# A change to a kernel

A Trainium2 kernel in raw Bass. Each change is traced through the code before it is run; then its result is given, and at the end why.

## The kernel

This version passes the check below. Parts that the changes do not touch are left out, as marked.

~~~python
from contextlib import ExitStack
import numpy as np
import concourse.bass as bass
from concourse import mybir
F32 = mybir.dt.float32
F32R = mybir.dt.float32r
BF16 = mybir.dt.bfloat16
I32 = mybir.dt.int32
ALU = mybir.AluOpType
ACT = mybir.ActivationFunctionType
AX = mybir.AxisListType
P = 128
CH = 512
SCORE_SCALE = 0.125
# ... lines 15 to 18 left out
START = 1
# ... lines 20 to 25 left out
def layernorm_and_weights(nc, x, qweights, scales, lora_a, lora_b, xnt, wt):
    n_layers, _, D = qweights.shape
    R = lora_a.shape[1]
    n_chunks = x.shape[0]
    halves = D // P
    groups = D // 16
    with ExitStack() as ctx:
        def sb(name, shape, dt=F32):
            return ctx.enter_context(nc.sbuf_tensor(name, shape, dt))
        sems = []
        def sem(name):
            sems.append(ctx.enter_context(nc.semaphore(name)))
            return sems[-1]
        ident = sb("a_ident", [P, P])
        minus_half = sb("a_minus_half", [P, 4])
# ... lines 41 to 48 left out
        x_in = sb("a_x_in", [P, 2, 4, D])
        stats = sb("a_stats", [P, 2, 4, 6])
        mv = sb("a_mv", [P, 2, 4, 2])
        wait_here = sb("a_wait_here", [P, 1])
        var_eps = sb("a_var_eps", [P, 2, 4])
        rstd = sb("a_rstd", [P, 2, 4])
        xn = sb("a_xn", [P, 2, 4, D])
        xt = sb("a_xt", [P, 2, halves, CH])
        ps_w = ctx.enter_context(nc.psum_tensor("a_ps_w", [P, 2, halves * D], F32))
        ps_b = ctx.enter_context(nc.psum_tensor("a_ps_b", [P, CH], F32))
        ps_x = ctx.enter_context(nc.psum_tensor("a_ps_x", [P, 2, halves, CH], F32))
        ident_zero = sem("a_ident_zero")
        ident_ready = sem("a_ident_ready")
        w_loaded = sem("a_w_loaded")
# ... lines 63 to 69 left out
        x_loaded = [sem(f"a_x_loaded{b}") for b in range(2)]
        stats_done = sem("a_stats_done")
        mv_done = sem("a_mv_done")
        var_done = sem("a_var_done")
        rstd_done = sem("a_rstd_done")
# ... lines 75 to 79 left out
        with nc.Block() as block:
# ... lines 81 to 143 left out
            def _(pe):
                pe.wait_ge(ident_ready, START + 1)
                def turn_lora_b(l):
                    if l >= 1:
                        pe.wait_ge(lbt_ready, START + l)
                    for h in range(halves):
                        mm = pe.matmul(ps_b[0:R, h * P:(h + 1) * P], lb_in[:, l, h, :], ident[:, :],
# ... lines 151 to 155 left out
                for l in range(n_layers):
# ... lines 157 to 166 left out
                    for s in range(halves):
                        mm = pe.matmul(ps_w[:, l % 2, s * D:(s + 1) * D], la_in[:, l, s * P:(s + 1) * P],
                                       lbt[:, l % 2], start=False, stop=True, skip_group_check=True)
                    mm.then_inc(w_summed, 1)
                with pe.Fori(0, n_chunks // 2) as i:
                    for b in range(2):
                        pe.wait_ge(xn_done, START + 2 * i + b + 1)
                        pe.wait_ge(xt_ready, START + 2 * i)
                        for s in range(halves):
                            for t in range(4):
                                mm = pe.transpose(ps_x[:, b, s, t * P:(t + 1) * P],
# ... lines 178 to 180 left out
            def _(act):
                def take_lora_b(l):
# ... lines 183 to 185 left out
                    nc.scalar.copy(lbt[:, l % 2], ps_b[0:R, 0:D]).then_inc(lbt_ready, 1)
                take_lora_b(0)
                for l in range(n_layers):
# ... lines 189 to 191 left out
                    nc.scalar.copy(w_t[:, l], ps_w[:, l % 2]).then_inc(wt_ready, 1)
                with act.Fori(0, n_chunks // 2) as i:
                    for b in range(2):
                        act.wait_ge(x_turned, START + 2 * i + b + 1)
                        act.wait_ge(xt_stored[b], START + 16 * i)
                        nc.scalar.copy(xt[:, b], ps_x[:, b]).then_inc(xt_ready, 1)
# ... lines 198 to 251 left out
def attention(nc, xnt, w_qkv, b_qkv, parts, max_kept, kept, inverses, ot):
    n_chunks, _, halves, _ = xnt.shape
    n_b = n_chunks // 4
    n_pairs = w_qkv[0].shape[0] // 2
    N = n_b * n_pairs
    S = 4 * CH
    with ExitStack() as ctx:
        def sb(name, shape, dt=F32):
            return ctx.enter_context(nc.sbuf_tensor(name, shape, dt))
        sems = []
        def sem(name):
            sems.append(ctx.enter_context(nc.semaphore(name)))
            return sems[-1]
        ident = sb("ident", [P, P])
# ... lines 266 to 273 left out
        bias = sb("bias", [P, 3])
# ... lines 275 to 303 left out
        scale = sb("scale", [P, 2, CH])
        o_out = sb("o_out", [P, 2, CH])
        ps_s = ctx.enter_context(nc.psum_tensor("ps_s", [P, 2, 2 * CH], F32))
        ps_bg = ctx.enter_context(nc.psum_tensor("ps_bg", [P, 2, CH], F32))
        ps_o = ctx.enter_context(nc.psum_tensor("ps_o", [P, CH], F32))
        ps_fin = ctx.enter_context(nc.psum_tensor("ps_fin", [P, CH], F32))
# ... lines 310 to 314 left out
        w_loaded = sem("w_loaded")
# ... lines 316 to 360 left out
        with nc.Block() as block:
            @block.sync
            def _(sp):
                def load_weights(j):
                    sp.wait_ge(proj_read, START + NPROJ * j)
                    pair = j % n_pairs
                    for m in range(3):
                        for s in range(halves):
                            sp.dma_start(w_in[:, s, m, :].rearrange("p (n h) -> p n h", n=2),
                                         w_qkv[m].rearrange("(a n) (s p) h -> a s p n h", n=2, p=P)[pair, s]
                                         ).then_inc(w_loaded, 16)
                        sp.dma_start(bias[:, m:m + 1],
                                     b_qkv[m].rearrange("(a n) (h o) -> a (n h) o", n=2, o=1)[pair]
                                     ).then_inc(w_loaded, 16)
                def load_x(batch, c):
                    sp.wait_ge(proj_done, START + NPROJ * n_pairs * batch)
# ... lines 377 to 383 left out
                def install(j, c):
# ... lines 385 to 387 left out
                    for dst, src in ((qq[:, :, cols(c)], of[0:2].rearrange("z p h t -> (z p) h t")),
                                     (kk[0:64, :, cols(c)], of[2]), (kk[64:128, :, cols(c)], of[2]),
                                     (qm[0:64, :, cols(c)], of[0]), (kl[0:64, :, cols(c)], of[3])):
                        sp.dma_start(dst.bitcast(F32), src).then_inc(stack_in[c], 16)
# ... lines 392 to 427 left out
                def spread_inverse(i, c):
# ... lines 429 to 431 left out
                    for h in range(2):
                        sp.dma_start(scale[64 * h:64 * h + 64, c % 2, :],
                                     inverses[c % 2, h:h + 1].to_broadcast([64, CH])).then_inc(scale_in[c % 2], 16)
                def store_heads(i, c):
                    sp.wait_ge(o_ready, START + nth(i, c) + 1)
                    sp.dma_start(ot[i // n_pairs, i % n_pairs, 3 - c], o_out[:, c % 2]).then_inc(o_stored[c % 2], 16)
# ... lines 438 to 451 left out
                for i in range(N):
                    more = i + 1 < N
# ... lines 454 to 467 left out
                    if more:
# ... lines 469 to 472 left out
                    if more:
                        keep_split(i + 1, 1)
                        keep_split(i + 1, 0)
                    if i + 2 < N:
                        load_weights(i + 2)
                        if (i + 2) % n_pairs == 0:
                            for c in PROJ_CHUNKS:
                                load_x((i + 2) // n_pairs, c)
                    spread_masked(i, 1)
                    if more:
# ... lines 483 to 486 left out
                    if more:
# ... lines 488 to 490 left out
                    if more:
                        install_max(i + 1, 3)
                    spread_masked(i, 0)
                    if more:
# ... lines 495 to 498 left out
                    if more:
# ... lines 500 to 502 left out
                    if more:
# ... lines 504 to 506 left out
                    if more:
# ... lines 508 to 510 left out
                    if more:
# ... lines 512 to 523 left out
            def _(pool):
                g = nc.gpsimd
                for tile in (ident, ident_bf, never_above, mask_q):
                    g.memset(tile[:, :], 0.0).then_inc(zeroed, 1)
                pool.wait_ge(zeroed, START + 4)
                for tile in (ident, ident_bf):
# ... lines 530 to 543 left out
                for i in range(N):
                    n = 0
                    for t in range(LAST_TILE[1] + 1):
# ... lines 547 to 555 left out
                        if t == FIRST_TILE[group]:
# ... lines 557 to 560 left out
                            for h in range(2):
                                pr = probs[h][:, probs_slot(i, t)]
                                g.tensor_tensor(acc[h][:, group % 2, :], pr[:, 0:CH], pr[:, CH:2 * CH], ALU.add).then_inc(added, 1)
                            n += 2
                            continue
                        for kb, q0, w, at in tile:
                            for h in range(2):
                                pool.wait_ge(added, START + POOL_OPS * i + n - 1)
                                g.tensor_tensor(acc[h][:, group % 2, q0:q0 + w], acc[h][:, group % 2, q0:q0 + w],
                                                probs[h][:, probs_slot(i, t), at:at + w], ALU.add).then_inc(added, 1)
                                n += 1
            @block.tensor
            def _(pe):
                def project(j, u):
                    c, m = PROJ_CHUNKS[u // 3], u % 3
                    if u == 0:
                        pe.wait_ge(w_loaded, START + 144 * (j + 1))
                        pe.wait_ge(max_read, START + NMAX * j)
                    if m == 0:
                        pe.wait_ge(xs_loaded[c], START + 16 * (j // n_pairs + 1))
                    if u >= 2:
                        pe.wait_ge(proj_read, START + NPROJ * j + u - 1)
                    for s in range(halves):
                        mm = pe.matmul(ps_bg[:, u % 2, :], w_in[:, s, m, :], xs[:, c, s, :],
                                       start=(s == 0), stop=(s == halves - 1))
                    mm.then_inc(proj_done, 1)
# ... lines 587 to 596 left out
                def turn_max(j, c, before):
                    pe.wait_ge(max_ready, START + 4 * j + (3 - c) + 1)
                    pe.wait_ge(fin_read, START + before)
                    pe.matmul(ps_fin[0:8, 0:P], neg_max[:, c, :], ident[:, :],
                              start=True, stop=True).then_inc(fin_written, 1)
                def turn_values(c, before):
                    pe.wait_ge(fin_read, START + before)
                    for r in range(4):
                        mm = pe.transpose(ps_fin[:, r * P:(r + 1) * P], vt[:, CH * c + r * P:CH * c + (r + 1) * P],
                                          ident[:, :])
                    mm.then_inc(fin_written, 1)
                def denominators(i, group, before):
                    pe.wait_ge(fin_read, START + before)
                    if group:
                        pe.wait_ge(added, START + POOL_OPS * i + pool_ops_before(LAST_TILE[group] + 1))
                        for h in range(2):
                            mm = pe.matmul(ps_fin[64 * h:64 * h + 64, :], ones64[:, :], acc[h][:, group % 2, :],
                                           start=True, stop=True, skip_group_check=True)
                    else:
                        for t in range(FIRST_TILE[0], NT):
                            for kb, q0, w, at in TILES[t][1]:
                                for h in range(2):
                                    mm = pe.matmul(ps_fin[64 * h:64 * h + 64, q0:q0 + w], ones64[:, :],
                                                   probs[h][:, probs_slot(i, t), at:at + w],
                                                   start=(kb == 0), stop=(kb == 3), skip_group_check=True)
                    mm.then_inc(fin_written, 1)
# ... lines 623 to 632 left out
                def scores(t, h, n):
# ... lines 634 to 638 left out
                    pe.matmul(out, kk[:, h, kb * P:(kb + 1) * P], qq[:, h, q], start=True, stop=False,
                              skip_group_check=True)
                    mm = pe.matmul(out, kl[:, h, kb * P:(kb + 1) * P], qm[:, h, q], start=False,
                                   stop=not diagonal, skip_group_check=True)
                    if diagonal:
                        mm = pe.matmul(ps_s[:, h, at:at + P], ident_bf[:, :], never_above[:, :], start=False,
                                       stop=True, skip_group_check=True)
                    if n == 1:
                        mm.then_inc(s_ready, 1)
                def weighted(i, t, n):
# ... lines 649 to 656 left out
                    for h in range(2):
                        mm = pe.matmul(ps_o[64 * h:64 * h + 64, q0:q0 + w], v[:, kb, 64 * h:64 * h + 64],
                                       probs[h][:, probs_slot(i, t), at:at + w], start=first, stop=last,
                                       skip_group_check=True)
                    if n == 1:
                        mm.then_inc(pv_done, 1)
# ... lines 663 to 709 left out
            def _(act):
                def high(j, u):
# ... lines 712 to 718 left out
                    nc.scalar.activation(split[k % 2][:, 2 * m, :], ps_bg[:, u % 2, :], ACT.Identity,
                                         bias=bias[:, m:m + 1]).then_inc(hi_ready, 1)
                def evacuate(j, kind, c, written):
                    act.wait_ge(fin_written, START + written)
                    if kind == "vt":
                        nc.scalar.copy(v[:, 4 * c:4 * c + 4, :].rearrange("p b h -> p (b h)"), ps_fin[:, :]
                                       ).then_inc(fin_read, 1)
                    elif kind == "mt":
                        act.wait_ge(row_kept, START + 64 * j)
                        nc.scalar.copy(m_row[:, c, :], ps_fin[0:8, 0:P]).then_inc(fin_read, 1)
                        masked_weight(j, c, written)
                    else:
                        act.wait_ge(den_sq_in, START + 32 * nth(j, c))
                        nc.scalar.copy(den_rows[:, :], ps_fin[:, :]).then_inc(fin_read, 1)
                def masked_weight(j, c, written):
                    act.wait_ge(fin_read, START + written)
                    act.wait_ge(e_kept, START + 64 * j)
                    nc.scalar.activation(e8[:, c, :], m_row[:, c, :].bitcast(F32), ACT.Relu,
                                         scale=-SCORE_SCALE).then_inc(above_ready, 1)
                    act.wait_ge(above_ready, START + nth(j, c) + 1)
                    nc.scalar.activation(e8[:, c, :], e8[:, c, :], ACT.Exp, bias=masked_bias[32:40, 0:1],
                                         scale=-1.0).then_inc(e_ready, 1)
                act.wait_ge(w_loaded, START + 144)
# ... lines 742 to 746 left out
                for i in range(N):
                    for t in range(NT):
                        group, tile = TILES[t]
                        width = tile[1][3] + tile[1][2]
                        for h in range(2):
# ... lines 752 to 759 left out
                            nc.scalar.activation(probs[h][:, probs_slot(i, t), 0:width], ps_s[:, h, 0:width], ACT.Exp,
                                                 scale=SCORE_SCALE).then_inc(p_ready, 1)
# ... lines 762 to 772 left out
            def _(dve):
                e = nc.vector
                def low(j, u):
                    c, m = PROJ_CHUNKS[u // 3], u % 3
                    if m == 2:
                        dve.wait_ge(proj_done, START + NPROJ * j + u + 1)
                        e.tensor_scalar(vt[:, cols(c)], ps_bg[:, u % 2, :], bias[:, 2:3], None,
                                        ALU.add).then_inc(proj_read, 1)
# ... lines 781 to 783 left out
                    e.scalar_tensor_tensor(part[:, 2 * m + 1, :], ps_bg[:, u % 2, :], bias[:, m:m + 1],
                                           part[:, 2 * m, :].bitcast(F32), ALU.add, ALU.subtract
# ... lines 786 to 792 left out
                def take_max(j, n):
# ... lines 794 to 798 left out
                    if u == qb // 4:
                        e.tensor_tensor_reduce(junk[:, n % 2, 0:w], ps_bg[:, n % 2, 0:w], mask_q[:, CH - w:CH], 1.0,
                                               3 * NEVER, ALU.add, ALU.max, to).then_inc(max_read, 1)
# ... lines 802 to 809 left out
                def scan(j, c):
                    e.tensor_tensor_scan(out=v_sum[:, cols(c)], data0=ones_row[:, :], data1=vt[:, cols(c)],
                                         initial=0.0, op0=ALU.mult, op1=ALU.add).then_inc(sums_ready, 1)
# ... lines 813 to 815 left out
                    e.tensor_tensor(v_tail[:, c:c + 1], v_tail[:, c + 1:c + 2], v_sum[:, CH * c + CH - 1:CH * c + CH],
                                    ALU.add).then_inc(tail_ready, 1)
# ... lines 818 to 831 left out
                def invert(i, group):
# ... lines 833 to 836 left out
                    e.tensor_tensor(total[:, :, :], den_sq[:, :, :], masked_den[:, i % 2, group], ALU.add
# ... lines 838 to 841 left out
                def normalise(i, group):
# ... lines 843 to 846 left out
                    e.tensor_tensor(o_out[:, group % 2, :], num[:, group % 2, :], scale[:, group % 2, :], ALU.mult
# ... lines 848 to 863 left out
                dve.wait_ge(w_loaded, START + 144)
# ... lines 865 to 879 left out
                                masked_part(i, g)
                            if n == 6 * (LAST_TILE[g] + 1):
                                take_numerator(i, g)
                        for u in range(NPROJ):
                            if PROJ_SLOT[u] == n and i + 1 < N:
                                low(i + 1, u)
                        for u in range(NMAX):
                            if MAX_AT[u] == n and i + 1 < N:
                                take_max(i + 1, u)
                        for k, (kind, c, at) in enumerate(FIN):
                            if at == n and kind == "vt" and values_pair(i, kind, c) < N:
                                scan(values_pair(i, kind, c), c)
                        for g in GROUPS:
                            if n == INVERT_SLOT[g]:
                                invert(i, g)
                            if n == NORMAL_SLOT[g]:
                                normalise(i, g)
# ... lines 897 to 908 stand in the diff
        sems = []
        def sem(name):
            sems.append(ctx.enter_context(nc.semaphore(name)))
            return sems[-1]
        ident = sb("c_ident", [P, P])
        minus_half = sb("c_minus_half", [P, 4])
        wo = sb("c_wo", [P, n_pairs, D])
        w = sb("c_w", [P, 2 * n_blk, halves, D])
        b_out_row = sb("c_b_out_row", [P, D])
        b1_row = sb("c_b1_row", [P, n_blk, D])
# ... lines 919 to 962 stand in the diff
            loads.append((b1_row[:, k, :], biases[2 * k:2 * k + 1, :].to_broadcast([P, D])))
            for s in range(halves):
                half = slice(s * P, (s + 1) * P)
                loads.append((b2[:, k, s:s + 1], biases[2 * k + 1:2 * k + 2, half].rearrange("o p -> p o")))
                loads.append((ga[:, k, s:s + 1], gamma[k:k + 1, half].rearrange("o p -> p o")))
                loads.append((be[:, k, s:s + 1], beta[k:k + 1, half].rearrange("o p -> p o")))
        start_counts(nc, sems)
# ... lines 970 to 996 stand in the diff
                nc.gpsimd.memset(minus_half[:, :], -0.5).then_inc(zeroed, 1)
                pool.wait_ge(zeroed, START + 2)
# ... lines 999 to 1092 stand in the diff
                    e.memset(wait_here[:, :], 0.0)
                    for t in range(4):
# ... lines 1095 to 1136 stand in the diff
    n_heads, _, H = w_key.shape
    n_chunks = B * S // CH
    halves = D // P
    n_pairs = n_heads // 2
    xnt = nc.dram_tensor("xn_turned", [n_chunks, P, halves, CH], F32).ap()
    wt = nc.dram_tensor("weights_turned", [qweights.shape[0], P, halves, D], F32).ap()
    ot = nc.dram_tensor("heads_turned", [B, n_pairs, 4, P, CH], F32).ap()
    x = residual.rearrange("b (c t p) d -> (b c) p t d", c=S // CH, p=P)
    y = out.rearrange("b (c t p) d -> (b c) p t d", c=S // CH, p=P)
    layernorm_and_weights(nc, x, qweights, scales, lora_a, lora_b, xnt, wt)
    parts = nc.dram_tensor("high_and_low", [2, 4, 4, P // 2, 2, CH], F32).ap()
    max_kept = nc.dram_tensor("maxima", [2, 4, 8, P], F32).ap()
    kept = nc.dram_tensor("masked_weights", [2, 4, 8, P], F32).ap()
    inverses = nc.dram_tensor("inverse_sums", [2, 2, CH], F32).ap()
    attention(nc, xnt, [w_query, w_key, w_values], [b_query, b_key, b_values], parts, max_kept, kept,
              inverses, ot)
    feed_forward(nc, x, ot, wt, w_output.rearrange("n h e -> (n h) e"), b_output, biases, ln_gamma, ln_beta, y)
_INS = ["L0_attn_residual", "L0_attn_W_key", "L0_attn_W_query", "L0_attn_W_values", "L0_attn_W_output",
# ... lines 1155 to 1171 left out
~~~

## The check

Each version is built for the chip and then run in the instruction-level simulator with its race detector on. The run must end, and the outputs must be finite and agree with the reference within bounds. A version can fail by a data race, a semaphore race, a deadlock, NaN or inf, wrong values, a read of memory that it has not written, or a refusal by the build. The simulator fills memory that was never written with NaN and refuses most reads of bytes that still belong to an earlier tile. The race detector takes semaphore waits and drains, with what follows from them, as order. Queue order serves between TensorE's matmuls and transposes, except in the row-tile case below; on another engine it does not order a compute instruction's write after an earlier compute instruction's read, whatever the distance. It also counts as data races, when nothing orders them, two engines on one PSUM bank and 32-partition quadrant, reads included; two matmuls from different row tiles of one tiling mode into one bank and quadrant; and two Pool instructions in which different Q7 cores both read or both write the same 16 partitions, the cores being counted from each operand's start partition. A wait on an engine's compute instruction covers its earlier compute instructions. Most reads of SBUF or PSUM bytes last written under another tensor's name are refused, padding included.

## Change 1, to the kernel above

~~~diff
--- before.py
+++ after.py
@@ -897,12 +897,14 @@
                 normalise(N - 1, 1)
                 invert(N - 1, 0)
                 normalise(N - 1, 0)
+LANES = 4
 def feed_forward(nc, x, ot, wt, w_out, b_out, biases, gamma, beta, out):
     n_chunks = x.shape[0]
     D = w_out.shape[1]
     halves = D // P
     n_pairs = w_out.shape[0] // P
     n_blk = gamma.shape[0]
+    n_rounds = n_chunks // 2
     with ExitStack() as ctx:
         def sb(name, shape, dt=F32):
             return ctx.enter_context(nc.sbuf_tensor(name, shape, dt))
@@ -919,44 +921,42 @@
         b2 = sb("c_b2", [P, n_blk, halves])
         ga = sb("c_ga", [P, n_blk, halves])
         be = sb("c_be", [P, n_blk, halves])
-        o_in = [sb(f"c_o_in{L}", [P, n_pairs, CH]) for L in range(2)]
-        x_in = [sb(f"c_x_in{L}", [P, 4, D]) for L in range(2)]
-        xb = [sb(f"c_xb{L}", [P, 4, D]) for L in range(2)]
-        x1 = [sb(f"c_x1{L}", [P, 4, D]) for L in range(2)]
-        y = [sb(f"c_y{L}", [P, 4, D]) for L in range(2)]
-        z = [sb(f"c_z{L}", [P, 4, D]) for L in range(2)]
-        ht = [sb(f"c_ht{L}", [P, halves, CH]) for L in range(2)]
-        yt = [sb(f"c_yt{L}", [P, halves, CH]) for L in range(2)]
-        fin = [sb(f"c_fin{L}", [P, 4, D]) for L in range(2)]
-        stats = [sb(f"c_stats{L}", [P, 4, 6]) for L in range(2)]
-        mv = [sb(f"c_mv{L}", [P, 4, 2]) for L in range(2)]
-        var_eps = [sb(f"c_var{L}", [P, 4]) for L in range(2)]
-        rstd = [sb(f"c_rstd{L}", [P, 4]) for L in range(2)]
-        ps_y = [ctx.enter_context(nc.psum_tensor(f"c_ps_y{L}", [P, 4, D], F32)) for L in range(2)]
-        ps_t = [ctx.enter_context(nc.psum_tensor(f"c_ps_t{L}", [P, halves, CH], F32)) for L in range(2)]
+        o_in = [sb(f"c_o_in{b}", [P, n_pairs, CH]) for b in range(2)]
+        x_in = [sb(f"c_x_in{b}", [P, 4, D]) for b in range(2)]
+        x1 = [sb(f"c_x1{L}", [P, 4, D]) for L in range(LANES)]
+        y = [sb(f"c_y{L}", [P, 4, D]) for L in range(LANES)]
+        z = [sb(f"c_z{L}", [P, 4, D]) for L in range(LANES)]
+        ht = [sb(f"c_ht{L}", [P, halves, CH]) for L in range(LANES)]
+        yt = [sb(f"c_yt{L}", [P, halves, CH]) for L in range(LANES)]
+        stats = [sb(f"c_stats{L}", [P, 4, 6]) for L in range(LANES)]
+        mv = [sb(f"c_mv{L}", [P, 4, 2]) for L in range(LANES)]
+        var_eps = [sb(f"c_var{L}", [P, 4]) for L in range(LANES)]
+        rstd = [sb(f"c_rstd{L}", [P, 4]) for L in range(LANES)]
+        ps = [ctx.enter_context(nc.psum_tensor(f"c_ps{L}", [P, 2, CH], F32)) for L in range(LANES)]
+        ps_y = [ps[L][:, :, :].rearrange("p b (t d) -> p (b t) d", d=D) for L in range(LANES)]
         wait_here = sb("c_wait_here", [P, 1])
         zeroed = sem("c_zeroed")
         ident_ready = sem("c_ident_ready")
+        wo_loaded = sem("c_wo_loaded")
         w_loaded = sem("c_w_loaded")
-        o_loaded = [sem(f"c_o_loaded{L}") for L in range(2)]
-        x_loaded = [sem(f"c_x_loaded{L}") for L in range(2)]
-        xb_ready = [sem(f"c_xb_ready{L}") for L in range(2)]
-        y_summed = [sem(f"c_y_summed{L}") for L in range(2)]
-        y_taken = [sem(f"c_y_taken{L}") for L in range(2)]
-        stats_done = [sem(f"c_stats_done{L}") for L in range(2)]
-        mv_done = [sem(f"c_mv_done{L}") for L in range(2)]
-        var_done = [sem(f"c_var_done{L}") for L in range(2)]
-        rstd_done = [sem(f"c_rstd_done{L}") for L in range(2)]
-        z_ready = [sem(f"c_z_ready{L}") for L in range(2)]
-        z_turned = [sem(f"c_z_turned{L}") for L in range(2)]
-        t_taken = [sem(f"c_t_taken{L}") for L in range(2)]
-        h_summed = [sem(f"c_h_summed{L}") for L in range(2)]
-        h_ready = [sem(f"c_h_ready{L}") for L in range(2)]
-        stored = [sem(f"c_stored{L}") for L in range(2)]
+        o_loaded = [sem(f"c_o_loaded{b}") for b in range(2)]
+        x_loaded = [sem(f"c_x_loaded{b}") for b in range(2)]
+        xb_ready = [sem(f"c_xb_ready{b}") for b in range(2)]
+        y_summed = [sem(f"c_y_summed{L}") for L in range(LANES)]
+        y_taken = [sem(f"c_y_taken{L}") for L in range(LANES)]
+        stats_done = [sem(f"c_stats_done{L}") for L in range(LANES)]
+        mv_done = [sem(f"c_mv_done{L}") for L in range(LANES)]
+        var_done = [sem(f"c_var_done{L}") for L in range(LANES)]
+        rstd_done = [sem(f"c_rstd_done{L}") for L in range(LANES)]
+        z_ready = [sem(f"c_z_ready{L}") for L in range(LANES)]
+        z_turned = [sem(f"c_z_turned{L}") for L in range(LANES)]
+        t_taken = [sem(f"c_t_taken{L}") for L in range(LANES)]
+        h_summed = [sem(f"c_h_summed{L}") for L in range(LANES)]
+        h_ready = [sem(f"c_h_ready{L}") for L in range(LANES)]
+        stored = [sem(f"c_stored{L}") for L in range(LANES)]
         YS = 2 + n_blk
         ZS = 1 + n_blk
-        loads = [(wo[:, :, :], w_out.rearrange("(a p) d -> p a d", p=P)),
-                 (b_out_row[:, :], b_out.rearrange("(o d) -> o d", o=1).to_broadcast([P, D]))]
+        loads = [(b_out_row[:, :], b_out.rearrange("(o d) -> o d", o=1).to_broadcast([P, D]))]
         for l in range(2 * n_blk):
             loads.append((w[:, l], wt[l]))
         for k in range(n_blk):
@@ -970,27 +970,34 @@
         with nc.Block() as block:
             @block.sync
             def _(sp):
+                def load(g):
+                    b = g % 2
+                    if g >= 2:
+                        sp.wait_ge(y_summed[(g - 2) % LANES], START + YS * ((g - 2) // LANES) + 1)
+                    sp.dma_start(o_in[b][:, :, :], ot.rearrange("b a c p t -> b c p a t")[g // 4, 3 - g % 4]
+                                 ).then_inc(o_loaded[b], 16)
+                    if g >= 2:
+                        sp.wait_ge(y_taken[(g - 2) % LANES], START + YS * ((g - 2) // LANES) + 1)
+                    sp.dma_start(x_in[b][:, :, :], x[g]).then_inc(x_loaded[b], 16)
+                def store(g):
+                    L = g % LANES
+                    sp.wait_ge(y_taken[L], START + YS * (g // LANES) + YS)
+                    sp.dma_start(out[g], y[L][:, :, :]).then_inc(stored[L], 16)
+                sp.dma_start(wo[:, :, :], w_out.rearrange("(a p) d -> p a d", p=P)).then_inc(wo_loaded, 16)
+                load(0)
+                load(1)
                 for dst, src in loads:
                     sp.dma_start(dst, src).then_inc(w_loaded, 16)
-                def load(i, L):
-                    g = (2 * i + L) % n_chunks
-                    sp.dma_start(o_in[L][:, :, :], ot.rearrange("b a c p t -> b c p a t")[g // 4, 3 - g % 4]
-                                 ).then_inc(o_loaded[L], 16)
-                    sp.dma_start(x_in[L][:, :, :], x[g]).then_inc(x_loaded[L], 16)
-                for L in range(2):
-                    load(0, L)
-                with sp.Fori(0, n_chunks // 2) as i:
-                    for L in range(2):
-                        sp.wait_ge(xb_ready[L], START + i + 1)
-                        sp.wait_ge(y_summed[L], START + YS * i + 1)
-                        load(i + 1, L)
-                    for L in range(2):
-                        sp.wait_ge(y_taken[L], START + YS * i + YS)
-                        sp.dma_start(out[2 * i + L], fin[L][:, :, :]).then_inc(stored[L], 16)
-                for L in range(2):
-                    sp.wait_ge(stored[L], START + 16 * (n_chunks // 2))
-                    sp.wait_ge(o_loaded[L], START + 16 * (n_chunks // 2 + 1))
-                    sp.wait_ge(x_loaded[L], START + 16 * (n_chunks // 2 + 1))
+                load(2)
+                load(3)
+                for i in range(n_rounds):
+                    for g in (2 * i + 4, 2 * i + 5):
+                        if g < n_chunks:
+                            load(g)
+                    store(2 * i)
+                    store(2 * i + 1)
+                for L in range(LANES):
+                    sp.wait_ge(stored[L], START + 16 * (n_chunks // LANES))
             @block.gpsimd
             def _(pool):
                 nc.gpsimd.memset(ident[:, :], 0.0).then_inc(zeroed, 1)
@@ -999,94 +1006,149 @@
                 nc.gpsimd.affine_select(out=ident[:, :], in_=ident[:, :], compare_op=ALU.not_equal, fill=1.0,
                                         base=0, pattern=[[-1, P]], channel_multiplier=1).then_inc(ident_ready, 1)
                 pool.wait_ge(w_loaded, START + 16 * len(loads))
-                with pool.Fori(0, n_chunks // 2) as i:
-                    for L in range(2):
-                        pool.wait_ge(x_loaded[L], START + 16 * i + 16)
-                        pool.wait_ge(y_taken[L], START + YS * i)
-                        nc.gpsimd.tensor_tensor(xb[L][:, :, :], x_in[L][:, :, :],
-                                                b_out_row[:, :].unsqueeze(1).to_broadcast([P, 4, D]),
-                                                ALU.add).then_inc(xb_ready[L], 1)
-                    for k in range(ZS):
-                        for L in range(2):
-                            pool.wait_ge(var_done[L], START + ZS * i + k + 1)
-                            nc.gpsimd.tensor_tensor(rstd[L][:, :], var_eps[L][:, :], minus_half[:, :],
-                                                    ALU.pow).then_inc(rstd_done[L], 1)
+                def add_bias(g):
+                    b = g % 2
+                    pool.wait_ge(x_loaded[b], START + 16 * (g // 2 + 1))
+                    nc.gpsimd.tensor_tensor(x_in[b][:, :, :], x_in[b][:, :, :],
+                                            b_out_row[:, :].unsqueeze(1).to_broadcast([P, 4, D]),
+                                            ALU.add).then_inc(xb_ready[b], 1)
+                def invert_root(g, k):
+                    L = g % LANES
+                    n = ZS * (g // LANES) + k
+                    pool.wait_ge(var_done[L], START + n + 1)
+                    nc.gpsimd.tensor_tensor(rstd[L][:, :], var_eps[L][:, :], minus_half[:, :],
+                                            ALU.pow).then_inc(rstd_done[L], 1)
+                for g in range(2):
+                    add_bias(g)
+                for g in range(2):
+                    invert_root(g, 0)
+                for i in range(n_rounds):
+                    more = i + 1 < n_rounds
+                    for k in range(n_blk):
+                        if more and k > 0:
+                            add_bias(2 * i + 1 + k)
+                        for g in (2 * i, 2 * i + 1):
+                            invert_root(g, k + 1)
+                        if more and k != 1:
+                            invert_root(2 * i + 2 + k // 2, 0)
             @block.tensor
             def _(pe):
                 pe.wait_ge(ident_ready, START + 1)
-                pe.wait_ge(w_loaded, START + 16 * len(loads))
-                def turn_z(i, k, L):
-                    pe.wait_ge(z_ready[L], START + ZS * i + k + 1)
-                    pe.wait_ge(h_ready[L], START + n_blk * i + max(k - 1, 0))
+                def heads_out(g, quarters):
+                    L, b = g % LANES, g % 2
+                    if 0 in quarters:
+                        pe.wait_ge(o_loaded[b], START + 16 * (g // 2 + 1))
+                        pe.wait_ge(y_taken[L], START + YS * (g // LANES))
+                    for t in quarters:
+                        for a in range(n_pairs):
+                            mm = pe.matmul(ps_y[L][:, t, :], o_in[b][:, a, t * P:(t + 1) * P], wo[:, a, :],
+                                           start=(a == 0 and t % 2 == 0), stop=(a == n_pairs - 1),
+                                           skip_group_check=True)
+                    if 3 in quarters:
+                        mm.then_inc(y_summed[L], 1)
+                def turn_z(g, k):
+                    L = g % LANES
+                    pe.wait_ge(z_ready[L], START + ZS * (g // LANES) + k + 1)
                     for s in range(halves):
                         for t in range(4):
-                            mm = pe.transpose(ps_t[L][:, s, t * P:(t + 1) * P], z[L][:, t, s * P:(s + 1) * P],
+                            mm = pe.transpose(ps[L][:, s, t * P:(t + 1) * P], z[L][:, t, s * P:(s + 1) * P],
                                               ident[:, :])
                     mm.then_inc(z_turned[L], 1)
-                with pe.Fori(0, n_chunks // 2) as i:
-                    for L in range(2):
-                        pe.wait_ge(o_loaded[L], START + 16 * i + 16)
-                        pe.wait_ge(y_taken[L], START + YS * i)
-                        for t in range(4):
-                            for a in range(n_pairs):
-                                mm = pe.matmul(ps_y[L][:, t, :], o_in[L][:, a, t * P:(t + 1) * P], wo[:, a, :],
-                                               start=(a == 0 and t % 2 == 0), stop=(a == n_pairs - 1),
-                                               skip_group_check=True)
-                        mm.then_inc(y_summed[L], 1)
-                    for L in range(2):
-                        turn_z(i, 0, L)
-                    for k in range(n_blk):
-                        for L in range(2):
-                            if k == 0:
-                                pe.wait_ge(t_taken[L], START + ZS * i + 1)
-                            else:
-                                pe.wait_ge(h_ready[L], START + n_blk * i + k)
-                            pe.wait_ge(y_taken[L], START + YS * i + 1 + k)
-                            for t in range(4):
-                                for s in range(halves):
-                                    mm = pe.matmul(ps_y[L][:, t, :], ht[L][:, s, t * P:(t + 1) * P], w[:, 2 * k, s, :],
-                                                   start=(s == 0 and t % 2 == 0), stop=(s == halves - 1),
-                                                   skip_group_check=True)
-                            mm.then_inc(y_summed[L], 1)
-                        for L in range(2):
-                            turn_z(i, k + 1, L)
-                        for L in range(2):
-                            pe.wait_ge(t_taken[L], START + ZS * i + k + 2)
-                            for s in range(halves):
-                                for r in range(halves):
-                                    mm = pe.matmul(ps_t[L][:, s, :], w[:, 2 * k + 1, r, s * P:(s + 1) * P], yt[L][:, r, :],
-                                                   start=(r == 0), stop=(r == halves - 1))
-                            mm.then_inc(h_summed[L], 1)
-                    for L in range(2):
-                        pe.wait_ge(h_ready[L], START + n_blk * i + n_blk)
-                        for t in range(4):
-                            for s in range(halves):
-                                mm = pe.transpose(ps_y[L][:, t, s * P:(s + 1) * P], ht[L][:, s, t * P:(t + 1) * P],
-                                                  ident[:, :])
-                        mm.then_inc(y_summed[L], 1)
+                def first_linear(g, k):
+                    L = g % LANES
+                    if k == 0:
+                        pe.wait_ge(t_taken[L], START + ZS * (g // LANES) + 1)
+                    else:
+                        pe.wait_ge(h_ready[L], START + n_blk * (g // LANES) + k)
+                    for t in range(4):
+                        for s in range(halves):
+                            mm = pe.matmul(ps_y[L][:, t, :], ht[L][:, s, t * P:(t + 1) * P], w[:, 2 * k, s, :],
+                                           start=(s == 0 and t % 2 == 0), stop=(s == halves - 1),
+                                           skip_group_check=True)
+                    mm.then_inc(y_summed[L], 1)
+                def second_linear(g, k):
+                    L = g % LANES
+                    pe.wait_ge(t_taken[L], START + ZS * (g // LANES) + k + 2)
+                    for s in range(halves):
+                        for r in range(halves):
+                            mm = pe.matmul(ps[L][:, s, :], w[:, 2 * k + 1, r, s * P:(s + 1) * P], yt[L][:, r, :],
+                                           start=(r == 0), stop=(r == halves - 1))
+                    mm.then_inc(h_summed[L], 1)
+                def turn_back(g):
+                    L = g % LANES
+                    pe.wait_ge(h_ready[L], START + n_blk * (g // LANES) + n_blk)
+                    for t in range(4):
+                        for s in range(halves):
+                            mm = pe.transpose(ps_y[L][:, t, s * P:(s + 1) * P], ht[L][:, s, t * P:(t + 1) * P],
+                                              ident[:, :])
+                    mm.then_inc(y_summed[L], 1)
+                pe.wait_ge(wo_loaded, START + 16)
+                heads_out(0, range(4))
+                heads_out(1, range(4))
+                pe.wait_ge(w_loaded, START + 16 * len(loads))
+                for i in range(n_rounds):
+                    a, b = 2 * i, 2 * i + 1
+                    c, d = 2 * i + 2, 2 * i + 3
+                    more = c < n_chunks
+                    turn_z(a, 0)
+                    turn_z(b, 0)
+                    if more:
+                        heads_out(c, (0, 1))
+                    first_linear(a, 0)
+                    first_linear(b, 0)
+                    if more:
+                        heads_out(c, (2, 3))
+                    turn_z(a, 1)
+                    turn_z(b, 1)
+                    second_linear(a, 0)
+                    second_linear(b, 0)
+                    first_linear(a, 1)
+                    first_linear(b, 1)
+                    if more:
+                        heads_out(d, (0, 1))
+                    turn_z(a, 2)
+                    turn_z(b, 2)
+                    second_linear(a, 1)
+                    second_linear(b, 1)
+                    first_linear(a, 2)
+                    first_linear(b, 2)
+                    if more:
+                        heads_out(d, (2, 3))
+                    turn_z(a, 3)
+                    turn_z(b, 3)
+                    second_linear(a, 2)
+                    second_linear(b, 2)
+                    turn_back(a)
+                    turn_back(b)
             @block.scalar
             def _(act):
                 act.wait_ge(w_loaded, START + 16 * len(loads))
-                with act.Fori(0, n_chunks // 2) as i:
-                    for L in range(2):
-                        act.wait_ge(z_turned[L], START + ZS * i + 1)
-                        act.wait_ge(y_summed[L], START + YS * i)
-                        nc.scalar.copy(ht[L][:, :, :], ps_t[L][:, :, :]).then_inc(t_taken[L], 1)
+                def take_first(g):
+                    L = g % LANES
+                    act.wait_ge(z_turned[L], START + ZS * (g // LANES) + 1)
+                    act.wait_ge(y_summed[L], START + YS * (g // LANES))
+                    nc.scalar.copy(ht[L][:, :, :], ps[L][:, :, :]).then_inc(t_taken[L], 1)
+                def gelu(g, k):
+                    L = g % LANES
+                    act.wait_ge(z_turned[L], START + ZS * (g // LANES) + k + 2)
+                    act.wait_ge(h_summed[L], START + n_blk * (g // LANES) + k)
+                    for s in range(halves):
+                        a = nc.scalar.activation(yt[L][:, s, :], ps[L][:, s, :], ACT.Gelu,
+                                                 bias=be[:, k, s:s + 1], scale=ga[:, k, s:s + 1])
+                    a.then_inc(t_taken[L], 1)
+                for i in range(n_rounds):
+                    take_first(2 * i)
+                    take_first(2 * i + 1)
                     for k in range(n_blk):
-                        for L in range(2):
-                            act.wait_ge(z_turned[L], START + ZS * i + k + 2)
-                            act.wait_ge(h_summed[L], START + n_blk * i + k)
-                            for s in range(halves):
-                                a = nc.scalar.activation(yt[L][:, s, :], ps_t[L][:, s, :], ACT.Gelu,
-                                                         bias=be[:, k, s:s + 1], scale=ga[:, k, s:s + 1])
-                            a.then_inc(t_taken[L], 1)
+                        gelu(2 * i, k)
+                        gelu(2 * i + 1, k)
             @block.vector
             def _(dve):
                 e = nc.vector
-                dve.wait_ge(w_loaded, START + 16 * len(loads))
-                def normalised(i, k, L, src):
-                    n = ZS * i + k
-                    dve.wait_ge(y_taken[L], START + YS * i + k + 1)
+                def normalised(g, k, src):
+                    L = g % LANES
+                    n = ZS * (g // LANES) + k
+                    dve.wait_ge(y_taken[L], START + YS * (g // LANES) + k + 1)
                     for t in range(4):
                         e.bn_stats(stats[L][:, t, :], src[:, t, :]).then_inc(stats_done[L], 1)
                     dve.wait_ge(stats_done[L], START + 4 * n + 4)
@@ -1095,42 +1157,65 @@
                         e.bn_aggr(mv[L][:, t, :], stats[L][:, t, :]).then_inc(mv_done[L], 1)
                     dve.wait_ge(mv_done[L], START + 4 * n + 4)
                     e.tensor_scalar(var_eps[L][:, :], mv[L][:, :, 1], LN_EPS, None, ALU.add).then_inc(var_done[L], 1)
-                def scaled(i, k, L, src):
-                    n = ZS * i + k
+                def scaled(g, k, src):
+                    L = g % LANES
+                    n = ZS * (g // LANES) + k
                     dve.wait_ge(rstd_done[L], START + n + 1)
                     dve.wait_ge(z_turned[L], START + n)
                     for t in range(4):
                         a = e.tensor_scalar(z[L][:, t, :], src[:, t, :], mv[L][:, t, 0:1], rstd[L][:, t:t + 1],
                                             ALU.subtract, ALU.mult)
                     a.then_inc(z_ready[L], 1)
-                with dve.Fori(0, n_chunks // 2) as i:
-                    for L in range(2):
-                        dve.wait_ge(y_summed[L], START + YS * i + 1)
-                        dve.wait_ge(xb_ready[L], START + i + 1)
-                        e.tensor_tensor(x1[L][:, :, :], ps_y[L][:, :, :], xb[L][:, :, :], ALU.add).then_inc(y_taken[L], 1)
-                        normalised(i, 0, L, x1[L])
-                    for L in range(2):
-                        scaled(i, 0, L, x1[L])
+                def take_heads(g):
+                    L, b = g % LANES, g % 2
+                    dve.wait_ge(y_summed[L], START + YS * (g // LANES) + 1)
+                    dve.wait_ge(xb_ready[b], START + g // 2 + 1)
+                    e.tensor_tensor(x1[L][:, :, :], ps_y[L], x_in[b][:, :, :], ALU.add).then_inc(y_taken[L], 1)
+                    normalised(g, 0, x1[L])
+                def take_first(g, k):
+                    L = g % LANES
+                    dve.wait_ge(y_summed[L], START + YS * (g // LANES) + 2 + k)
+                    if k == 0:
+                        dve.wait_ge(stored[L], START + 16 * (g // LANES))
+                    e.tensor_tensor(y[L][:, :, :], ps_y[L], b1_row[:, k, :].unsqueeze(1).to_broadcast([P, 4, D]),
+                                    ALU.add).then_inc(y_taken[L], 1)
+                    normalised(g, k + 1, y[L])
+                def take_second(g, k):
+                    L = g % LANES
+                    dve.wait_ge(h_summed[L], START + n_blk * (g // LANES) + k + 1)
+                    for s in range(halves):
+                        a = e.scalar_tensor_tensor(ht[L][:, s, :], ps[L][:, s, :], b2[:, k, s:s + 1],
+                                                   ht[L][:, s, :], ALU.add, ALU.add)
+                    a.then_inc(h_ready[L], 1)
+                def finish(g):
+                    L = g % LANES
+                    dve.wait_ge(y_summed[L], START + YS * (g // LANES) + YS)
+                    dve.wait_ge(z_ready[L], START + ZS * (g // LANES) + ZS)
+                    e.tensor_tensor(y[L][:, :, :], ps_y[L], x1[L][:, :, :], ALU.add).then_inc(y_taken[L], 1)
+                take_heads(0)
+                take_heads(1)
+                scaled(0, 0, x1[0])
+                scaled(1, 0, x1[1])
+                dve.wait_ge(w_loaded, START + 16 * len(loads))
+                for i in range(n_rounds):
+                    a, b = 2 * i, 2 * i + 1
+                    c, d = 2 * i + 2, 2 * i + 3
+                    more = c < n_chunks
                     for k in range(n_blk):
-                        for L in range(2):
-                            dve.wait_ge(y_summed[L], START + YS * i + 2 + k)
-                            e.tensor_tensor(y[L][:, :, :], ps_y[L][:, :, :],
-                                            b1_row[:, k, :].unsqueeze(1).to_broadcast([P, 4, D]),
-                                            ALU.add).then_inc(y_taken[L], 1)
-                            normalised(i, k + 1, L, y[L])
-                        for L in range(2):
-                            scaled(i, k + 1, L, y[L])
-                        for L in range(2):
-                            dve.wait_ge(h_summed[L], START + n_blk * i + k + 1)
-                            for s in range(halves):
-                                a = e.scalar_tensor_tensor(ht[L][:, s, :], ps_t[L][:, s, :], b2[:, k, s:s + 1],
-                                                           ht[L][:, s, :], ALU.add, ALU.add)
-                            a.then_inc(h_ready[L], 1)
-                    for L in range(2):
-                        dve.wait_ge(y_summed[L], START + YS * i + YS)
-                        dve.wait_ge(stored[L], START + 16 * i)
-                        e.tensor_tensor(fin[L][:, :, :], ps_y[L][:, :, :], x1[L][:, :, :], ALU.add
-                                        ).then_inc(y_taken[L], 1)
+                        take_first(a, k)
+                        take_first(b, k)
+                        scaled(a, k + 1, y[a % LANES])
+                        scaled(b, k + 1, y[b % LANES])
+                        if more and k == 0:
+                            take_heads(c)
+                            scaled(c, 0, x1[c % LANES])
+                        if more and k == 2:
+                            take_heads(d)
+                            scaled(d, 0, x1[d % LANES])
+                        take_second(a, k)
+                        take_second(b, k)
+                    finish(a)
+                    finish(b)
 def program(nc, residual, w_key, w_query, w_values, w_output, b_key, b_query, b_values, b_output,
             qweights, scales, biases, lora_a, lora_b, ln_gamma, ln_beta, out):
     B, S, D = residual.shape
~~~

### Trace

1. The diff in order.
   - `LANES = 4` and `n_rounds = n_chunks // 2` are new.
   - Tiles: `x1,y,z,ht,yt,stats,mv,var_eps,rstd` go to four lanes; `xb` and `fin` go away; `o_in`, `x_in` stay at two. `ps_y`/`ps_t` become one `ps[L]` of two banks with a view `ps_y[L]`.
   - Semaphores: `wo_loaded` is new; most others go to four; `o_loaded,x_loaded,xb_ready` stay per parity. `wo` leaves `loads`.
   - SP: `load(g)`, `store(g)`, unrolled rounds.
   - Pool: `add_bias(g)` in place on `x_in`, `invert_root(g, k)`, new order.
   - PE: functions per chunk, `heads_out` in halves.
   - ACT: per chunk.
   - DVE: `take_heads`, `take_first`, `take_second`, `finish`, where `finish` now writes `y`.

2. Sizes. `turn_z(a, 3)` and `first_linear(a, 2)` imply n_blk = 3, so YS = 5 and ZS = 4. `b2[:, k, s:s+1]` with two `turn_z` halves, and two t per bank in `ps_y`, fit D = 256, halves = 2. PSUM: 4 lanes x 2 banks = 8 banks, the whole of PSUM. SBUF: five 4 KiB tiles x 4 lanes = 80 KiB, plus `x_in` 8, `w` 12 and a few more, far below 208 KiB. The view `"p b (t d) -> p (b t) d"` merges contiguous dims. Space closes.

3. Does sharing `ps[L]` between the two old tensors race? For chunk g, r = g // 4:
   - `heads_out` waits `y_taken[L]` at START + 5r, so the lane's previous `finish` has read.
   - `turn_z(g, 0)` waits `z_ready`, which follows the `take_heads` read on DVE.
   - `first_linear(g, 0)` waits `t_taken` START + 4r + 1, after the ACT copy.
   - `turn_z(g, k+1)` waits `z_ready`, after `take_first` read the banks.
   - `second_linear` waits `t_taken` START + 4r + k + 2, after Gelu.
   - the next `first_linear`, or `turn_back`, waits `h_ready`, after `take_second`.
   Each handover has its wait, which is what the Trainium skill's PSUM page asks for per bank and quadrant. Closed.

4. Do the accumulation bits survive the halves of `heads_out`? t = 0, a = 0 clears bank 0 of the lane, and t = 1 overwrites on clear bits; t = 2 does the same in bank 1. What PE issues between the halves goes to other lanes' banks. Closed by `start=(a == 0 and t % 2 == 0)`.

5. Reuse of SBUF tiles.
   - `y[L]`: `take_first` at k = 0 waits `stored[L]` START + 16r; for k > 0 its `y_summed` follows `turn_z(g, k)`, which waited for `scaled`. `finish` waits `z_ready` START + 4r + 4.
   - `x1[L]`: rewritten after `y_summed`, itself after `y_taken` of the old `finish`.
   - `mv`, `stats`: `normalised` waits `y_taken` of an instruction issued after the old `scaled`.
   - `ht`: ACT waits `y_summed` START + 5r, after `turn_back`.
   - `yt`: Gelu waits `h_summed` START + 3r + k.
   - `x_in[b]`: `load(g)` waits `y_taken` of chunk g - 2.
   No open conflict.

6. SP order. It issues `wo`, `load(0)`, `load(1)`, all `loads`, then `load(2)`. For `x_in[0]`, `load(2)` waits `y_taken[0]` >= START + 1. That needs `take_heads(0)`, which needs `xb_ready[0]` >= START + 1. Pool waits `w_loaded` first, and those DMAs are already issued. So `load(2)` and `load(3)` complete, and `x_loaded[0]` reaches START + 32. Next `load(4)` waits `y_summed[2]` START + 1 and then `y_taken[2]` START + 1, the latter from `take_heads(2)`. This is fine if `take_heads(2)` runs.

7. Pool by hand. The prelude runs `add_bias(0)`, `add_bias(1)`, `invert_root(0, 0)`, `invert_root(1, 0)`. Now `xb_ready[0]` = START + 1 and `xb_ready[1]` = START + 1. Round i = 0, `more` true (`attention` takes four chunks per batch, so n_chunks >= 4):
   - k = 0: `if more and k > 0` is false, so no `add_bias`. `invert_root(0, 1)`, `invert_root(1, 1)`. Then `if more and k != 1` is true: `invert_root(2*i + 2 + 0, 0)` = `invert_root(2, 0)`, which waits `var_done[2]` >= START + 1.
   - k = 1: `add_bias(2*i + 1 + 1)` = `add_bias(2)`.
   So the bias of chunk 2 comes after the root of chunk 2 on the Pool queue.

8. Who raises `var_done[2]`? To START + 1, only `normalised(2, 0, x1[2])`, inside `take_heads(2)`. DVE, round 0, k = 0: `take_first(0, 0)`, `take_first(1, 0)`, `scaled(0, 1)`, `scaled(1, 1)`, `take_heads(2)`. The last has `dve.wait_ge(xb_ready[b], START + g // 2 + 1)` with b = 0, g = 2: START + 2. `xb_ready[0]` is raised only by `add_bias` of even chunks, and stands at START + 1. Could another increment meet it? `add_bias(1)` raises `xb_ready[1]`, not this one. So DVE waits for `add_bias(2)`, which sits behind `invert_root(2, 0)`, which waits for `var_done[2]`, which sits behind the DVE wait. The cycle is closed on every schedule.

9. Is the cycle reached? PE round 0: `turn_z(0,0)`, `turn_z(1,0)`, `heads_out(2, (0,1))` with `o_loaded[0]` START + 32 from `load(2)`, `first_linear(0,0)`, `first_linear(1,0)`, `heads_out(2, (2,3))`. ACT supplies `t_taken`. DVE gets `y_summed` START + 2 on lanes 0 and 1, and Pool's two roots of k = 0 let `scaled` pass. Both engines arrive at their waits. PE then stops, because `take_second(0, 0)` lies behind `take_heads(2)` on DVE: `first_linear(0, 1)` never gets `h_ready[0]` START + 1. SP stops in `load(4)` on `y_taken[2]`.

10. Remaining places: the odd chunk at k = 2 has `add_bias(2*i + 3)` before `invert_root(2*i + 3, 0)`, so only the even chunk is out of order. The `stored` counts, START + 16 * (n_chunks // 4), agree with one store per chunk per lane. No race or NaN was found on the stretch before the stall.

11. Weighing: the Pool/DVE circular wait in round 0 of `feed_forward` is certain and is the only fault found. The forecast is that the run never ends: Pool stands at `var_done[2]` and DVE at `xb_ready[0]`.

Verdict before the run: it deadlocks (chance of passing: 2 in 100).

### Result

The version deadlocked.

~~~text
DeadlockException: Deadlock detected!
simulate(): machine quiescent with 63 timeline(s) still parked — deadlock:
  core 0 I-23268: parked on SemWait { wait: SyncWait { sync_type: semaphore, id: 192, ant_name: Some("c_y_taken2"), wait_mode: sem_ge_imm, wait_value: Some(2), wait_reg: None }, receive_overhead_ns: 0 }
  core 0 I-23323: parked on SemWait { wait: SyncWait { sync_type: semaphore, id: 204, ant_name: Some("c_var_done2"), wait_mode: sem_ge_imm, wait_value: Some(2), wait_reg: None }, receive_overhead_ns: 35 }
  core 0 I-23562: parked on SemWait { wait: SyncWait { sync_type: semaphore, id: 226, ant_name: Some("c_h_ready0"), wait_mode: sem_ge_imm, wait_value: Some(2), wait_reg: None }, receive_overhead_ns: 29 }
[cut]
~~~

## Trying a fix

Steps 7 and 8 found this. The cut message shows SP at c_y_taken2, Pool at c_var_done2 and PE at c_h_ready0, each wanting 2, START + 1. DVE's wait is not visible. Pool must add chunk 2's bias before taking its root.

~~~diff
--- before.py
+++ after.py
@@ -1026,6 +1026,6 @@
                     more = i + 1 < n_rounds
                     for k in range(n_blk):
-                        if more and k > 0:
-                            add_bias(2 * i + 1 + k)
+                        if more and k != 1:
+                            add_bias(2 * i + 2 + k // 2)
                         for g in (2 * i, 2 * i + 1):
                             invert_root(g, k + 1)
~~~

Each next-round bias now precedes its root: chunk 2i + 2 at k = 0, chunk 2i + 3 at k = 2, once each, so the counts stay. The earlier bias waits on `load(2 * i + 2)`, which needs only `take_heads(2 * i)` of the round before or the prelude, so no new cycle closes. Rewriting `x_in` still follows `y_taken`. The main risk is a race or wrong value that the stall hid; the printed handovers show none. Chance of passing: 90 in 100.

The patched version passed the check.

The run confirms that bias before root ends the stall and that nothing it hid fails the check; the patched version was not run on a chip. It cures the fault and gives up no part of the change. The try's "needs only" is true of the load's own waits; on SP's queue the load also stands behind earlier loads and, from i = 2, behind `store(2 * i - 4)` and `store(2 * i - 3)`. What these need comes from the prelude or from rounds before i, so still no cycle closes. Its price is that `invert_root(2 * i, 1)` and `invert_root(2 * i + 1, 1)` now queue behind a bias that waits for `load(2 * i + 2)`. Directly ahead of `invert_root(2 * i + 2 + k // 2, 0)` would serve too (not run).

## Why change 1 failed

The deciding rule is that an engine meets its waits in queue order, so an increment queued behind a wait that depends on it never comes. Before the change, each pass of Pool's loop added both biases before any root of that pass. The Trainium skill's page on debugging hangs names unsatisfiable semaphore waits as a cause, so a chip would hang too (not run).

The trace in hindsight. The forecast was right, and steps 7 and 8 decided it. Step 9 also placed the stops of PE and SP. Step 7 bounded the chunk count from `attention`, because the shapes are not printed; the SP wait on `c_y_taken2` fits only `load(4)`, so more than four chunks exist. The patched version keeps the rest of the change as it was, and its pass supports the closures in steps 3 to 5 for the simulator only. No second fault showed.

To carry over. When one engine's work for the next chunk is interleaved by hand, write out each queue from the prelude on and check that no wait depends, directly or through other engines, on an increment queued behind it on the same engine.
